# A change to a kernel

A Trainium2 kernel in raw Bass. Each change is traced through the code before it is run; then its result is given, and at the end why.

## The inputs

From the reference program:

~~~python
kernel_name = 'mk_gps_d1_gnn_r8_d19ee9'
~~~

The reference program's inputs, by name, type and shape:

~~~text
x: float32 [2500, 256]
src: int32 [80000]
dst: int32 [80000]
edge_type_8: int32 [80000]
L0_gnn_basis: float32 [4, 256, 256]
L0_gnn_comp: float32 [8, 4]
L0_gnn_loop_weight: float32 [256, 256]
L0_gnn_bias_param: float32 [256]
L0_mix_Wq: float32 [256, 256]
L0_mix_Wkv: float32 [512, 256]
L0_mix_Wproj: float32 [256, 256]
L0_mix_bproj: float32 [256]
L0_ffn_ln1_w: float32 [256]
L0_ffn_ln2_w: float32 [256]
L0_ffn_wq: float32 [256, 256]
L0_ffn_wk: float32 [128, 256]
L0_ffn_wv: float32 [128, 256]
L0_ffn_wo: float32 [256, 256]
L0_ffn_router_w: float32 [8, 256]
L0_ffn_w1: float32 [8, 682, 256]
L0_ffn_w2: float32 [8, 256, 682]
L0_ffn_w3: float32 [8, 682, 256]
~~~

## The kernel

This version passes the check below. Parts that the changes do not touch are left out, as marked.

~~~python
import math
import concourse.bass as bass
import numpy as np
from concourse import mybir
from contextlib import ExitStack
F32, F32R, I32, U32 = mybir.dt.float32, mybir.dt.float32r, mybir.dt.int32, mybir.dt.uint32
ALU, ACT, AX = mybir.AluOpType, mybir.ActivationFunctionType, mybir.AxisListType
P = 128
NODES, C, EDGES = 2500, 256, 80000
K2 = C // P
TILES = math.ceil(NODES / P)
LAST = NODES - (TILES - 1) * P
# ... lines 13 to 24 left out
NE, HID = 8, 682
# ... lines 26 to 44 left out
class Memory:
# ... lines 46 to 51 left out
    def sem(self, name):
        return self.ctx.enter_context(self.nc.semaphore(f"{self.stage}_{name}"))
# ... lines 54 to 69 left out
def stage_projections(nc, t, keep):
    with ExitStack() as ctx:
# ... lines 72 to 91 left out
        const_loaded, pad_zero, x_loaded = m.sem("const_loaded"), m.sem("pad_zero"), m.sem("x_loaded")
        basis_loaded, dense_loaded = m.sem("basis_loaded"), m.sem("dense_loaded")
        stats_step, std_ready = m.sem("stats_step"), m.sem("std_ready")
        mix_step, rel_split, w_hi_ready, w_lo_ready = m.sem("mix_step"), m.sem("rel_split"), m.sem("w_hi_ready"), m.sem("w_lo_ready")
        ones_ready = m.sem("ones_ready")
        xn_ready, transposed, hi_ready, lo_ready = (m.sem(n) for n in ("xn_ready", "transposed", "hi_ready", "lo_ready"))
        chunk_done, h_by_act, h_by_dve = m.sem("chunk_done"), m.sem("h_by_act"), m.sem("h_by_dve")
        h_stored = [m.sem(f"h_stored{s}") for s in range(2)]
        relu_done, k_exp_ready, q_exp_ready = m.sem("relu_done"), m.sem("k_exp_ready"), m.sem("q_exp_ready")
        kv_ready, qb_ready, context_done, context_kept = (m.sem(n) for n in ("kv_ready", "qb_ready", "context_done", "context_kept"))
        block = ctx.enter_context(nc.Block())
        PAIRS = (TILES - 2) // 2
        CHUNKS = 6
# ... lines 105 to 127 left out
        def _(act):
# ... lines 129 to 135 left out
            nc.scalar.activation(w_hi[:, :, H_COLS:WIDE], dense[:, :, :], ACT.Copy).then_inc(w_hi_ready, 1)
            for r in range(RELS):
                act.wait_ge(mix_step, BASES * (r + 1))
                nc.scalar.activation(w_hi[:, :, r * C:(r + 1) * C], rel[:, r % 2, :, :], ACT.Copy).then_inc(w_hi_ready, 1)
            def hi(n, s):
                act.wait_ge(transposed, n + 1)
                nc.scalar.activation(x_hi[s][:, :, :], psum_t[s][:, 0:C].rearrange("p (k c) -> p k c", k=K2), ACT.Copy).then_inc(hi_ready, 1)
# ... lines 143 to 146 left out
            def tile(n, s, use):
                first = isinstance(n, int) and n == 0
                last = isinstance(n, int) and n == TILES - 1
                at = 2 * s
                for j, c in enumerate((0, 2)):
# ... lines 152 to 154 left out
                    nc.scalar.activation(h_out[:, s, c, :], banks[(at + c) % 4][:, :], ACT.Copy).then_inc(h_by_act, 1)
# ... lines 156 to 168 left out
        def _(pe):
# ... lines 170 to 182 left out
            def chunk(n, s, c):
                if not (isinstance(n, int) and n == 0 and c < 4):
                    if c in (0, 4):
                        pe.wait_ge(h_by_act, n * 2 + (c == 4))
                    elif c in (1, 5):
# ... lines 188 to 193 left out
            def tile(n, s, use):
                first = isinstance(n, int) and n == 0
                last = isinstance(n, int) and n == TILES - 1
# ... lines 197 to 220 left out
        def _(dve):
# ... lines 222 to 232 left out
            def normalise(n, s):
                nc.vector.tensor_scalar(xn[:, s, :], residual[:, bass.ds(n, 1), :].rearrange("p a c -> p (a c)"), mv[:, bass.ds(n, 1), 0],
                                        rstd[:, bass.ds(n, 1)], ALU.subtract, ALU.mult).then_inc(xn_ready, 1)
            def lo(n, s):
                dve.wait_ge(hi_ready, n + 1)
                nc.vector.tensor_tensor(x_lo[s][:, :, :], psum_t[s][:, 0:C].rearrange("p (k c) -> p k c", k=K2), x_hi[s][:, :, :].bitcast(F32),
                                        ALU.subtract).then_inc(lo_ready, 1)
            normalise(0, 0)
            dve.wait_ge(w_hi_ready, 1)
            nc.vector.tensor_tensor(w_lo[:, :, H_COLS:WIDE], dense[:, :, :], w_hi[:, :, H_COLS:WIDE].bitcast(F32), ALU.subtract).then_inc(w_lo_ready, 1)
            dve.wait_ge(basis_loaded, 16 * (BASES + 1))
            for r in range(RELS):
# ... lines 245 to 253 left out
                nc.vector.tensor_tensor(w_lo[:, :, r * C:(r + 1) * C], rel[:, r % 2, :, :], w_hi[:, :, r * C:(r + 1) * C].bitcast(F32),
                                        ALU.subtract).then_inc(w_lo_ready, 1)
            def tile(n, s, use):
                first = isinstance(n, int) and n == 0
                last = isinstance(n, int) and n == TILES - 1
# ... lines 259 to 292 left out
def stage_edges(nc, t, keep):
    with ExitStack() as ctx:
# ... lines 295 to 308 left out
        edges_loaded, targets_loaded, iota_made, prep, spread = (m.sem(n) for n in ("edges_loaded", "targets_loaded", "iota_made", "prep", "spread"))
        extremes_ready, worst_found, flag_ready, ready, numbers_stored = (m.sem(n) for n in ("extremes_ready", "worst_found", "flag_ready", "ready", "numbers_stored"))
        slot_filled, gathered, group_used = m.sem("slot_filled"), m.sem("gathered"), m.sem("group_used")
        gather_turns = m.sem("gather_turns")
        wide_ready, wide_used, wide_added = m.sem("wide_ready"), m.sem("wide_used"), m.sem("wide_added")
# ... lines 314 to 369 left out
        def _(dve):
# ... lines 371 to 378 left out
            nc.vector.tensor_tensor(in_window[:, :].rearrange("p (g e) -> p g e", e=GROUP), dst_f[:, :].rearrange("p (g e) -> p g e", e=GROUP),
                                    base_f[:, :].unsqueeze(2).to_broadcast([P, GROUPS, GROUP]), ALU.subtract).then_inc(prep, 1)
# ... lines 381 to 443 left out
def span_order():
    order = [("hot", LOOPED)]
# ... lines 446 to 464 left out
    before = None
    for m in range(SPAN_HEADS):
# ... lines 467 to 479 left out
        for i in range(steps):
# ... lines 481 to 487 left out
            elif m:
# ... lines 489 to 494 left out
def stage_spans(nc, t, keep):
    with ExitStack() as ctx:
# ... lines 497 to 504 left out
        gates_T = late_h[:, :, :].rearrange("p a c -> p (a c)")[0:NE, 0:BANK]
# ... lines 506 to 511 left out
        router = m.sb("router", [P, K2, NE])
        router_hi, router_lo = m.sb("router_hi", [P, K2, NE], F32R), m.sb("router_lo", [P, K2, NE], F32R)
        logits, top, probs_e, index_u = m.sb("logits", [P, SPAN, NE]), m.sb("top", [P, SPAN, NE]), m.sb("probs_e", [P, SPAN, NE]), m.sb("index_u", [P, SPAN, NE], U32)
        index, gates = logits, top
        hit = m.sb("hit", [P, 2, SPAN, NE])
# ... lines 517 to 545 left out
        slot_filled = [m.sem(f"slot_filled{s}") for s in range(RING)]
        gathered = [m.sem(f"gathered{s}") for s in range(RING)]
        gather_turns, hot_ready, summed, added = (m.sem(n) for n in ("gather_turns", "hot_ready", "summed", "added"))
        proj_loaded, v_weights_loaded, weights_loaded, wo_loaded = (
            m.sem(n) for n in ("proj_loaded", "v_weights_loaded", "weights_loaded", "wo_loaded"))
        rope_loaded = m.sem("rope_loaded")
        q_copied, q_turned, q_T_ready, attended, den_step, attn_ready, attn_turned, attn_T_ready, mixed, mix_added = (
            m.sem(n) for n in ("q_copied", "q_turned", "q_T_ready", "attended", "den_step", "attn_ready", "attn_turned", "attn_T_ready", "mixed", "mix_added"))
        ready, cleared, wv_hi_ready, wv_lo_ready = (m.sem(n) for n in ("ready", "cleared", "wv_hi_ready", "wv_lo_ready"))
        agg_turned, agg_added, norm_step, z_ready, squared, h_ready, h_turned, hi_ready, lo_ready, v_done, v_kept = (
            m.sem(n) for n in ("agg_turned", "agg_added", "norm_step", "z_ready", "squared", "h_ready", "h_turned", "hi_ready",
                               "lo_ready", "v_done", "v_kept"))
        late_squared, late_h_ready, late_turned, late_hi_ready, late_lo_ready = (
            m.sem(n) for n in ("late_squared", "late_h_ready", "late_turned", "late_hi_ready", "late_lo_ready"))
        late_stored, logits_done, peak_taken, exps_ready, gates_ready, gates_turned, gates_kept, gates_stored = (
            m.sem(n) for n in ("late_stored", "logits_done", "peak_taken", "exps_ready", "gates_ready", "gates_turned", "gates_kept", "gates_stored"))
        w_hi_ready, w_lo_ready, projected, rotated_ready, doubled, part_hi, part_lo = (
            m.sem(n) for n in ("w_hi_ready", "w_lo_ready", "projected", "rotated_ready", "doubled", "part_hi", "part_lo"))
        max_done, max_free, max_step, turned, maxima_ready = (m.sem(n) for n in ("max_done", "max_free", "max_step", "turned", "maxima_ready"))
        score_done, score_free, probs_free, y_ready, out_done, out_step, out_free = (
            m.sem(n) for n in ("score_done", "score_free", "probs_free", "y_ready", "out_done", "out_step", "out_free"))
# ... lines 567 to 616 left out
        def _(act):
# ... lines 618 to 626 left out
            nc.scalar.activation(mask[:, :], const[:, MASK:MASK + P], ACT.Copy)
            nc.scalar.activation(mask_T[:, :], const[:, MASK_T:MASK_T + P], ACT.Copy)
            nc.scalar.activation(ident_r[:, :], const[:, IDENT:IDENT + P], ACT.Copy).then_inc(ready, 1)
            act.wait_ge(v_weights_loaded, 64)
            nc.scalar.activation(router_hi[:, :, :], router[:, :, :], ACT.Copy)
            nc.scalar.activation(wv_hi[:, :, :], raw_w[:, 0, :, :], ACT.Copy).then_inc(wv_hi_ready, 1)
# ... lines 633 to 636 left out
            def mix(i, s):
                n = i * RING + s
                act.wait_ge(q_turned, n)
                nc.scalar.activation(q_row, row_of(q_all, n), ACT.Copy).then_inc(q_copied, 1)
                act.wait_ge(q_turned, n + 1)
                nc.scalar.activation(q_T, pq[:, 0:C].rearrange("p (k c) -> p k c", k=K2), ACT.Copy).then_inc(q_T_ready, 1)
                act.wait_ge(attn_turned, n + 1)
                nc.scalar.activation(attn_T, pq[:, C:2 * C].rearrange("p (k c) -> p k c", k=K2), ACT.Copy).then_inc(attn_T_ready, 1)
            def split_hi(number, place):
                if number >= 2:
                    act.wait_ge(projected, number - 1)
                nc.scalar.activation(w_hi[number % 2][:, :, :], raw_w[:, place, :, :], ACT.Copy).then_inc(w_hi_ready, 1)
            def parts(number, scale, outputs):
                act.wait_ge(doubled, number + 1)
                for out in outputs:
                    ins = nc.scalar.activation(out, p_b[0:out.shape[0], :], ACT.Copy, scale=scale)
# ... lines 653 to 660 left out
            def take_hi(out, weight, done, ready, j):
                for s in range(2):
                    act.wait_ge(done, j * 2 + s + 1)
                    for k in range(K2):
                        ins = nc.scalar.activation(out[:, k, s * C:(s + 1) * C].rearrange("p (t c) -> p t c", t=2),
                                                   p_max[s][:, :].rearrange("p (t k c) -> p t k c", t=2, k=K2)[:, :, k, :], ACT.Copy, scale=weight[:, k:k + 1])
                    ins.then_inc(ready, 1)
            def keep_values(j):
                act.wait_ge(v_done, j + 1)
                for kv in range(NKV):
                    ins = nc.scalar.activation(v[:, kv, j * SPAN:(j + 1) * SPAN, 0:HD],
                                               p_max[0][:, :].rearrange("p (t a c) -> p t a c", t=SPAN, a=NKV)[:, :, kv, :], ACT.Copy)
# ... lines 673 to 679 left out
            def take_maxima(m):
                act.wait_ge(turned, m + 1)
                nc.scalar.activation(q_max[m % NKV][HD:HD + 2, :], p_b[HD:HD + 2, :], ACT.Copy).then_inc(maxima_ready, 1)
            def keep_sum(m):
                act.wait_ge(probs_free, steps_before(m + 1) + 2)
                act.wait_ge(out_done, m * SPAN)
                nc.scalar.activation(y_T[:, :], p_y[0:HD + 1, :], ACT.Copy).then_inc(y_ready, 1)
# ... lines 687 to 703 left out
            def late_gates(j):
                act.wait_ge(gates_turned, j + 1)
                nc.scalar.activation(gates_T, p_max[1][0:NE, :], ACT.Copy).then_inc(gates_kept, 1)
                act.wait_ge(gates_kept, j + 1)
                act.dma_start(keep["gate_rows"][:, j * BANK:(j + 1) * BANK], gates_T).then_inc(gates_stored, 16)
            over_spans(act, mix, lambda i, s: None, {
                "rope": load_rope, "key_weights": lambda j, kv: split_hi(j * PROJECTIONS + kv, kv * (1 + PER_KV)),
# ... lines 711 to 713 left out
                "weights": lambda m: split_hi(number_of(m), place_of(m)),
# ... lines 715 to 720 left out
        def _(pe):
# ... lines 722 to 849 left out
            def late_logits(j):
                pe.wait_ge(late_lo_ready, j * 2 + 2)
                for n in range(SPAN):
                    tile = slice(n * P, (n + 1) * P)
                    ins = split_product(nc, p_max[0][:, n * NE:(n + 1) * NE], [late_hi[:, k, tile] for k in range(K2)], [late_lo[:, k, tile] for k in range(K2)],
                                        [router_hi[:, k, :] for k in range(K2)], [router_lo[:, k, :] for k in range(K2)], True, True)
                ins.then_inc(logits_done, 1)
            def late_gates(j):
                pe.wait_ge(gates_ready, j + 1)
                for n in range(SPAN):
                    ins = nc.tensor.transpose(p_max[1][0:NE, n * P:(n + 1) * P], gates[:, n, :], ident)
# ... lines 861 to 868 left out
        def _(dve):
# ... lines 870 to 879 left out
            nc.vector.tensor_tensor(router_lo[:, :, :], router[:, :, :], router_hi[:, :, :].bitcast(F32), ALU.subtract)
            nc.vector.tensor_tensor(wv_lo[:, :, :], raw_w[:, 0, :, :], wv_hi[:, :, :].bitcast(F32), ALU.subtract).then_inc(wv_lo_ready, 1)
# ... lines 882 to 913 left out
            def split_lo(number, place):
                dve.wait_ge(w_hi_ready, number + 1)
                nc.vector.tensor_tensor(w_lo[number % 2][:, :, :], raw_w[:, place, :, :], w_hi[number % 2][:, :, :].bitcast(F32), ALU.subtract).then_inc(w_lo_ready, 1)
# ... lines 917 to 946 left out
            def normal(j):
                then(nc.vector.tensor_scalar(value[:, 0, :], mv[:, :, 1], EPS_LN, None, ALU.add))
                root(0)
                for n in range(SPAN):
                    tile = SPAN * j + n
                    nc.vector.tensor_scalar(z[:, tile, :], residual[:, tile, :], mv[:, n, 0:1], inv[:, 0, n:n + 1], ALU.subtract, ALU.mult).then_inc(z_ready, 1)
# ... lines 953 to 963 left out
            def take_lo(out, hi, weight, done, ready, j):
                for s in range(2):
                    dve.wait_ge(done, j * 2 + s + 1)
                    cols = slice(s * C, (s + 1) * C)
                    for k in range(K2):
                        ins = nc.vector.scalar_tensor_tensor(out[:, k, cols].rearrange("p (t c) -> p t c", t=2),
                                                             p_max[s][:, :].rearrange("p (t k c) -> p t k c", t=2, k=K2)[:, :, k, :], weight[:, k:k + 1],
                                                             hi[:, k, cols].bitcast(F32).rearrange("p (t c) -> p t c", t=2), ALU.mult, ALU.subtract)
# ... lines 972 to 975 left out
            def key_low(j, kv):
                dve.wait_ge(part_hi, j * PROJECTIONS + kv + 1)
                x = slice(j * BANK, (j + 1) * BANK)
                nc.vector.tensor_tensor(k_lo[kv][0:HD, x], p_b[0:HD, :], k_hi[kv][0:HD, x].bitcast(F32), ALU.subtract).then_inc(part_lo, 1)
            def query_low(m):
                dve.wait_ge(part_hi, number_of(m) + 1)
                q = q_both[m % NKV]
                nc.vector.scalar_tensor_tensor(q[HD:P, :], p_b[HD:P, :], HD ** -0.5, q[HD:P, :].bitcast(F32), ALU.mult, ALU.subtract).then_inc(part_lo, 1)
# ... lines 984 to 989 left out
            def combine_maxima(m):
                done = m * COMBINE
                dve.wait_ge(max_free, steps_before(m + 1) + 2)
                nc.vector.tensor_reduce(neg_max[:, :], neg[:, m % NKV, :, 0:m // NH + 1], AX.X, ALU.min).then_inc(max_step, 1)
                dve.wait_ge(max_step, done + 1)
                nc.vector.tensor_copy(neg_hi[:, :], neg_max[:, :]).then_inc(max_step, 1)
                dve.wait_ge(max_step, done + 2)
                dve.wait_ge(turned, m)
                nc.vector.tensor_copy(columns[:, :, HD], neg_hi[:, :].bitcast(F32)).then_inc(max_step, 1)
                nc.vector.tensor_tensor(columns[:, :, HD + 1], neg_max[:, :], neg_hi[:, :].bitcast(F32), ALU.subtract).then_inc(max_step, 1)
            def add_output(m, half):
                for n in range(2 * half, 2 * half + 2):
                    done = m * SPAN + (n + 1)
                    one = inverse[:, n % 2:n % 2 + 1]
                    dve.wait_ge(out_done, done)
                    nc.vector.reciprocal(one, outs[n % 2][:, C:C + 1]).then_inc(out_step, 1)
                    dve.wait_ge(out_step, done)
                    row = z[:, SPAN * (m // NH) + n, :]
                    nc.vector.scalar_tensor_tensor(row, outs[n % 2][:, 0:C], one, row, ALU.mult, ALU.add).then_inc(out_free, 1)
            def late_value(j):
                dve.wait_ge(late_squared, SPAN * (j + 1))
                then(nc.vector.tensor_scalar(value[:, 2, :], mean_sq[:, 1, :], 1.0 / C, EPS_RMS, ALU.mult, ALU.add))
                dve.wait_ge(out_free, SPAN * NH * (j + 1) + 2)
                span = slice(SPAN * j, SPAN * (j + 1))
                nc.vector.tensor_tensor(residual[:, span, :], residual[:, span, :], z[:, span, :], ALU.add)
            def late_rows(j):
                root(2)
                scaled_rows(j, 2, late_h, late_h_ready)
            def spread(rows):
                return rows.unsqueeze(2).to_broadcast([P, SPAN, NE])
            def late_peak(j):
                dve.wait_ge(logits_done, j + 1)
                logit = p_max[0][:, 0:SPAN * NE].rearrange("p (t e) -> p t e", e=NE)
                then(nc.vector.tensor_reduce(peak[:, :], logit, AX.X, ALU.max))
                nc.vector.tensor_tensor(logits[:, :, :], logit, spread(peak[:, :]), ALU.subtract).then_inc(peak_taken, 1)
            def late_pick(j):
                dve.wait_ge(exps_ready, j + 1)
                then(nc.vector.tensor_reduce(total[:, :], probs_e[:, :, :], AX.X, ALU.add))
                then(nc.vector.reciprocal(scale[:, :], total[:, :]))
                then(nc.vector.tensor_tensor(probs_e[:, :, :], probs_e[:, :, :], spread(scale[:, :]), ALU.mult))
                for n in range(SPAN):
                    ins = nc.vector.max(top[:, n, :], probs_e[:, n, :])
                then(ins)
                for n in range(SPAN):
                    ins = nc.vector.max_index(index_u[:, n, :], top[:, n, :], probs_e[:, n, :])
                then(ins)
                nc.vector.tensor_copy(index[:, :, :], index_u[:, :, :])
                then(nc.vector.tensor_tensor(total[:, :], top[:, :, 0], top[:, :, 1], ALU.add))
                then(nc.vector.tensor_scalar(total[:, :], total[:, :], 1e-9, None, ALU.add))
                then(nc.vector.reciprocal(scale[:, :], total[:, :]))
                then(nc.vector.tensor_tensor(pair[:, :, :], top[:, :, 0:2], scale[:, :].unsqueeze(2).to_broadcast([P, SPAN, 2]), ALU.mult))
                for one in range(2):
                    ins = nc.vector.tensor_tensor(hit[:, one, :, :], spread(index[:, :, one]), window_iota[:, 0:NE].unsqueeze(1).to_broadcast([P, SPAN, NE]), ALU.is_equal)
                then(ins)
                for one in range(2):
                    ins = nc.vector.tensor_tensor(hit[:, one, :, :], hit[:, one, :, :], spread(pair[:, :, one]), ALU.mult)
                then(ins)
                nc.vector.tensor_tensor(gates[:, :, :], hit[:, 0, :, :], hit[:, 1, :, :], ALU.add).then_inc(gates_ready, 1)
            over_spans(dve, mix, sum_, {
                "hot": lambda g: make_hot(g // RING, g % RING), "sum": lambda g: add_sum(g // RING, g % RING),
                "key_weights": lambda j, kv: split_lo(j * PROJECTIONS + kv, kv * (1 + PER_KV)), "sums": add_sums, "normal": normal,
                "value_2": second_value, "h": h_rows, "h_lo": lambda j: take_lo(h_lo, h_hi, norm_w, hi_ready, lo_ready, j),
                "key_project": key_project, "key_double": key_low,
                "weights": lambda m: split_lo(number_of(m), place_of(m)), "project": lambda m: rotate(number_of(m)),
                "double": query_low, "maxima": maxima, "combine": combine_maxima, "out": add_output,
                "late_value": late_value, "late_rows": late_rows, "late_lo": lambda j: take_lo(late_lo, late_hi, norm2_w, late_hi_ready, late_lo_ready, j),
                "late_logits": late_peak, "late_pick": late_pick})
CHUNKS = HID // P
REST = HID - CHUNKS * P
REST_SHARE = P // REST
REST_GROUPS = math.ceil(NE / REST_SHARE)
TOKENS = 500
ROUNDS = NODES // TOKENS
GROUP_STEPS = ROUNDS * CHUNKS
def stage_experts(nc, t, keep):
    with ExitStack() as ctx:
        m = Memory(nc, ctx, "experts")
        h_hi, h_lo, acc_T = keep["h_hi"], keep["h_lo"], keep["acc_T"]
        raw_up, raw_down = m.sb("raw_up", [P, 2, K2, CHUNKS * P]), m.sb("raw_down", [P, CHUNKS, C])
        up_hi, up_lo = ([m.sb(f"up_{x}{s}", [P, 2, K2, CHUNKS * P], F32R) for s in range(2)] for x in ("hi", "lo"))
        down_hi, down_lo = ([m.sb(f"down_{x}{s}", [P, CHUNKS, C], F32R) for s in range(2)] for x in ("hi", "lo"))
        gate = m.sb("gate", [P, 2, NODES])
        hidden = m.sb("hidden", [P, 3, TOKENS])
# ... lines 1073 to 1078 stand in the diff
        one_done, three_done, silu_done, multiplied, gated, hi_done, lo_done, down_done, round_done, acc_added = (
            m.sem(n) for n in ("one_done", "three_done", "silu_done", "multiplied", "gated", "hi_done", "lo_done", "down_done", "round_done", "acc_added"))
        block = ctx.enter_context(nc.Block())
        TAIL = REST_GROUPS * ROUNDS
        MAIN = NE * GROUP_STEPS
        def over_groups(eng, group, tail):
            group(0, 0, 0)
            with eng.Fori(0, (NE - 2) // 2) as i:
                group(i * 2 + 1, 1, i)
                group(i * 2 + 2, 0, i + 1)
            group(NE - 1, 1, NE // 2 - 1)
            tail()
        def over_rounds(eng, g, round_):
            round_(g, g * GROUP_STEPS, 0, 0)
            with eng.Fori(1, ROUNDS) as r:
                round_(g, g * GROUP_STEPS + r * CHUNKS, r * TOKENS, r)
        def steps_of_tail():
            for n in range(TAIL):
                yield n, MAIN + n, n % CHUNKS, (n // ROUNDS) % 2, n % ROUNDS * TOKENS
        @block.sync
# ... lines 1099 to 1105 stand in the diff
                if isinstance(g, int) and g == 0:
                    load_tokens(TOKENS, NODES, tokens_loaded[1])
                if not (isinstance(g, int) and g <= 1):
                    sp.wait_ge(gated, (g - 1) * GROUP_STEPS)
                sp.dma_start(gate[:, s, :], keep["gate_rows"][bass.ds(g, 1), 0:NODES].rearrange("a n -> (a n)").partition_broadcast(P)).then_inc(gates_loaded[s], 16)
# ... lines 1111 to 1117 stand in the diff
                    sp.wait_ge(gated, (NE - 1) * GROUP_STEPS if j == 0 else MAIN + (j - 1) * ROUNDS)
                    for e in range(REST_SHARE):
                        top = P if e == REST_SHARE - 1 else (e + 1) * REST
                        expert = min(j * REST_SHARE + e, NE - 1)
                        sp.dma_start(gate[e * REST:top, s, :], keep["gate_rows"][expert, 0:NODES].partition_broadcast(top - e * REST)).then_inc(gates_loaded[s], 16)
            def load_tokens(start, end, loaded):
                for tensor, name in ((h_hi, "tokens_hi"), (h_lo, "tokens_lo")):
                    sp.dma_start(tensor[:, :, start:end].bitcast(F32), keep[name][:, :, start:end]).then_inc(loaded, 16)
            load_tokens(0, TOKENS, tokens_loaded[0])
            over_groups(sp, load, tail)
# ... lines 1128 to 1133 stand in the diff
                pool.sem_inc(split_turns, 1)
# ... lines 1135 to 1141 stand in the diff
                                        ALU.subtract).then_inc(weights_ready, 1)
            def tail():
                for j in range(REST_GROUPS):
                    split(NE + j, j % 2, 1)
# ... lines 1146 to 1151 stand in the diff
                    act.wait_ge(lo_done, n - 1)
                nc.scalar.activation(hidden[:, q % 3, :], psum_1[q % 3][:, 0:TOKENS], ACT.Silu).then_inc(silu_done, 1)
            def hi(n, q):
                act.wait_ge(gated, n + 1)
                if not (isinstance(n, int) and n < CHUNKS):
                    act.wait_ge(down_done, n - (CHUNKS - 1))
                nc.scalar.activation(hid_hi[:, q, :], hidden[:, q % 3, :], ACT.Copy).then_inc(hi_done, 1)
            def step(n, q):
                silu(n, q)
                if not (isinstance(n, int) and n == 0):
                    hi(n - 1, (q - 1) % CHUNKS)
            def tail():
                for _, n, q, _, _ in steps_of_tail():
                    step(n, q)
                hi(MAIN + TAIL - 1, CHUNKS - 1)
            def group(g, s, uses):
                over_rounds(act, g, lambda g, n, col, r: [step(n + c, c) for c in range(CHUNKS)])
            over_groups(act, group, tail)
        @block.tensor
        def _(pe):
            def up(n, q, s, c, col):
                if not (isinstance(n, int) and n < 2):
                    pe.wait_ge(multiplied, n - 1)
                cols, x = slice(c * P, (c + 1) * P), bass.ds(col, TOKENS)
                for w, (bank, done) in enumerate(((psum_1, one_done), (psum_3, three_done))):
                    split_product(nc, bank[q % 3][:, 0:TOKENS], [up_hi[s][:, w, k, cols] for k in range(K2)], [up_lo[s][:, w, k, cols] for k in range(K2)],
                                  [h_hi[:, k, x] for k in range(K2)], [h_lo[:, k, x] for k in range(K2)], True, True).then_inc(done, 1)
            def down(n, q, s, c, first, last, rounds):
                pe.wait_ge(lo_done, n + 1)
                if first and not (isinstance(rounds, int) and rounds == 0):
                    pe.wait_ge(acc_added, rounds)
                for k in range(K2):
                    rows = slice(k * P, (k + 1) * P)
                    ins = split_product(nc, psum_o[k][:, 0:TOKENS], [down_hi[s][:, c, rows]], [down_lo[s][:, c, rows]],
                                        [hid_hi[:, q, :]], [hid_lo[:, q, :]], first, last)
                ins.then_inc(down_done, 1)
                if last:
# ... lines 1189 to 1195 stand in the diff
                    for c in range(CHUNKS):
                        up(n + c, c, s, c, col)
                        if c >= 2:
                            down(n + (c - 2), c - 2, s, c - 2, c == 2, False, g * ROUNDS + r)
                        elif not (isinstance(n, int) and n == 0):
                            before = (1 - s) if isinstance(r, int) else s
                            down(n + (c - 2), CHUNKS - 2 + c, before, CHUNKS - 2 + c, False, c == 1, None)
                over_rounds(pe, g, round_)
            def tail():
                def tail_down(n):
                    if n < 0:
                        down(MAIN + n, CHUNKS + n, 1, CHUNKS + n, False, n == -1, None)
                    else:
# ... lines 1209 to 1215 stand in the diff
                tail_down(TAIL - 1)
            over_groups(pe, group, tail)
        @block.vector
        def _(dve):
            def add(rounds, col):
                dve.wait_ge(round_done, rounds + 1)
                for k in range(K2):
                    place = acc_T[:, k, bass.ds(col, TOKENS)]
                    ins = nc.vector.tensor_tensor(place, place, psum_o[k][:, 0:TOKENS], ALU.add)
                ins.then_inc(acc_added, 1)
            def lo(n, q):
                dve.wait_ge(hi_done, n + 1)
                nc.vector.tensor_tensor(hid_lo[:, q, :], hidden[:, q % 3, :], hid_hi[:, q, :].bitcast(F32), ALU.subtract).then_inc(lo_done, 1)
            def step(n, q, s, col):
                here = hidden[:, q % 3, :]
                dve.wait_ge(silu_done, n + 1)
                dve.wait_ge(three_done, n + 1)
                nc.vector.tensor_tensor(here, here, psum_3[q % 3][:, 0:TOKENS], ALU.mult).then_inc(multiplied, 1)
                dve.wait_ge(multiplied, n + 1)
                nc.vector.tensor_tensor(here, here, gate[:, s, bass.ds(col, TOKENS)], ALU.mult).then_inc(gated, 1)
                if not (isinstance(n, int) and n == 0):
                    lo(n - 1, (q - 1) % CHUNKS)
            def group(g, s, uses):
                dve.wait_ge(gates_loaded[s], uses * 16 + 16)
                def round_(g, n, col, r):
                    for c in range(CHUNKS):
                        if c == 2 and not (isinstance(n, int) and n == 0):
                            if isinstance(r, int):
                                add(g * ROUNDS - 1, NODES - TOKENS)
                            else:
                                add(g * ROUNDS + r - 1, col - TOKENS)
                        step(n + c, c, s, col)
                over_rounds(dve, g, round_)
            def tail():
                for i, n, q, s, col in steps_of_tail():
                    if i % ROUNDS == 0:
                        dve.wait_ge(gates_loaded[s], 16 * (NE // 2) + 16 * REST_SHARE * (i // ROUNDS // 2 + 1))
                    if i == 2:
                        add(NE * ROUNDS - 1, NODES - TOKENS)
                    if i >= 3:
                        add(NE * ROUNDS + i - 3, (i - 3) % ROUNDS * TOKENS)
                    step(n, q, s, col)
# ... lines 1258 to 1263 stand in the diff
def stage_output(nc, t, keep, out):
    with ExitStack() as ctx:
        m = Memory(nc, ctx, "output")
        residual, const, acc_T = keep["residual"], keep["const"], keep["acc_T"]
        part = [m.sb(f"part{s}", [P, K2, P]) for s in range(2)]
        rows = m.sb("rows", [P, 2, C])
        psum = [m.ps(f"turned{s}") for s in range(2)]
        part_ready, turned, rows_ready = m.sem("part_ready"), m.sem("turned"), m.sem("rows_ready")
        stored = [m.sem(f"stored{s}") for s in range(2)]
        block = ctx.enter_context(nc.Block())
        PAIRS = TILES // 2 - 1
        def over(eng, tile):
            tile(0, 0, 0, P)
            tile(1, 1, 0, P)
            with eng.Fori(1, PAIRS) as i:
                tile(i * 2, 0, i, P)
                tile(i * 2 + 1, 1, i, P)
            tile(TILES - 2, 0, PAIRS, P)
            tile(TILES - 1, 1, PAIRS, LAST)
        def opens(n):
            return isinstance(n, int) and n < 2
        @block.scalar
        def _(act):
            def tile(n, s, use, tall):
                if not opens(n):
                    act.wait_ge(turned, n - 1)
                nc.scalar.activation(part[s][:, :, 0:tall], acc_T[:, :, bass.ds(n * P, tall)], ACT.Copy).then_inc(part_ready, 1)
            over(act, tile)
        @block.tensor
        def _(pe):
            def tile(n, s, use, tall):
                pe.wait_ge(part_ready, n + 1)
                if not opens(n):
                    pe.wait_ge(rows_ready, n - 1)
                for k in range(K2):
                    ins = nc.tensor.transpose(psum[s][0:tall, k * P:(k + 1) * P], part[s][:, k, 0:tall], const[:, IDENT:IDENT + P])
                ins.then_inc(turned, 1)
            over(pe, tile)
        @block.vector
        def _(dve):
            def tile(n, s, use, tall):
                dve.wait_ge(turned, n + 1)
                if not opens(n):
                    dve.wait_ge(stored[s], use * 16)
                nc.vector.tensor_tensor(rows[0:tall, s, :], residual[0:tall, bass.ds(n, 1), :].rearrange("p a c -> p (a c)"), psum[s][0:tall, 0:C],
                                        ALU.add).then_inc(rows_ready, 1)
            over(dve, tile)
        @block.sync
        def _(sp):
            def tile(n, s, use, tall):
                sp.wait_ge(rows_ready, n + 1)
                sp.dma_start(out[bass.ds(n * P, tall), :], rows[0:tall, s, :]).then_inc(stored[s], 16)
            over(sp, tile)
            for s in range(2):
                sp.wait_ge(stored[s], 16 * (TILES // 2))
def program(nc, t, out):
    with ExitStack() as ctx:
        m = Memory(nc, ctx, "kept")
        keep = {"residual": m.sb("residual", [P, TILES, C]), "const": m.sb("const", [P, CONSTANTS]),
                "q_all": m.sb("q_all", [P, TILES, C]),
                "h_rows": nc.dram_tensor("h_rows", (PADDED, H_COLS), F32, kind="Internal").ap(),
                "tokens_hi": nc.dram_tensor("tokens_hi", (P, K2, PADDED), F32, kind="Internal").ap(),
                "tokens_lo": nc.dram_tensor("tokens_lo", (P, K2, PADDED), F32, kind="Internal").ap(),
                "row_numbers": nc.dram_tensor("row_numbers", (P, COLUMNS), I32, kind="Internal").ap(),
                "gate_rows": nc.dram_tensor("gate_rows", (NE, PADDED), F32, kind="Internal").ap()}
        keep["h_table"] = keep["h_rows"].rearrange("n (r c) -> (n r) c", r=RELS)
        keep["z"] = keep["q_all"]
        with ExitStack() as nodes:
            m = Memory(nc, nodes, "nodes")
            keep.update(context=m.sb("context", [P, K2, P + 4]))
            stage_projections(nc, t, keep)
            keep.update(agg_T=m.sb("agg_T", [P, K2, PADDED + WINDOW]), in_window=m.sb("in_window", [P, COLUMNS]),
                        base=m.sb("base", [P, GROUPS], I32), window_iota=m.sb("window_iota", [P, WINDOW]),
                        rows=m.sb("rows", [P, RING, GROUP, C]), slots=[m.sb(f"slot{s}", [P, GROUP], I32) for s in range(RING)])
            stage_edges(nc, t, keep)
            stage_spans(nc, t, keep)
        with ExitStack() as inner:
            m = Memory(nc, inner, "tokens")
            keep.update(h_hi=m.sb("h_hi", [P, K2, NODES], F32R), h_lo=m.sb("h_lo", [P, K2, NODES], F32R))
            keep["acc_T"] = keep["z"][:, :, :].rearrange("p t c -> p (t c)")[:, 0:K2 * NODES].rearrange("p (k n) -> p k n", k=K2)
            stage_experts(nc, t, keep)
            stage_output(nc, t, keep, out)
def attention_arrays(a):
# ... lines 1347 to 1351 left out
    up = np.stack([w1, w3], axis=1)
    whole = CHUNKS * P
    rest_up = np.zeros((REST_GROUPS, 2, C, P), up.dtype)
    rest_down = np.zeros((REST_GROUPS, P, C), w2.dtype)
    for e in range(NE):
# ... lines 1357 to 1394 left out
    return run(nc, [arrays], core_ids=[0]).results[0]["out"]
~~~

## The check

Each version is built for the chip and then run in the instruction-level simulator with its race detector on. The run must end, and the outputs must be finite and agree with the reference within bounds. A version can fail by a data race, a semaphore race, a deadlock, NaN or inf, wrong values, a read of memory that it has not written, or a refusal by the build. The simulator fills memory that was never written with NaN and refuses most reads of bytes that still belong to an earlier tile. The race detector takes semaphore waits and drains, with what follows from them, as order. Queue order serves between TensorE's matmuls and transposes, except in the row-tile case below; on another engine it does not order a compute instruction's write after an earlier compute instruction's read, whatever the distance. It also counts as data races, when nothing orders them, two engines on one PSUM bank and 32-partition quadrant, reads included; two matmuls from different row tiles of one tiling mode into one bank and quadrant; and two Pool instructions in which different Q7 cores both read or both write the same 16 partitions, the cores being counted from each operand's start partition. A wait on an engine's compute instruction covers its earlier compute instructions. Most reads of SBUF or PSUM bytes last written under another tensor's name are refused, padding included.

## Change 1, to the kernel above

~~~diff
--- before.py
+++ after.py
@@ -1073,6 +1073,7 @@
         hid_hi, hid_lo = m.sb("hid_hi", [P, CHUNKS, TOKENS], F32R), m.sb("hid_lo", [P, CHUNKS, TOKENS], F32R)
         psum_1, psum_3 = [m.ps(f"one{s}") for s in range(3)], [m.ps(f"three{s}") for s in range(3)]
         psum_o = [m.ps(f"out{k}") for k in range(K2)]
+        first_hi_ready, first_ready = m.sem("first_hi_ready"), m.sem("first_ready")
         tokens_loaded = [m.sem(f"tokens_loaded{s}") for s in range(2)]
         raw_loaded, split_turns, split_hi, weights_ready, acc_zero = (m.sem(n) for n in ("raw_loaded", "split_turns", "split_hi", "weights_ready", "acc_zero"))
         gates_loaded = [m.sem(f"gates_loaded{s}") for s in range(2)]
@@ -1099,7 +1100,8 @@
         def _(sp):
             def load(g, s, uses):
                 if not (isinstance(g, int) and g == 0):
-                    sp.wait_ge(weights_ready, g)
+                    sp.wait_ge(first_ready, 2)
+                    sp.wait_ge(weights_ready, g - 1)
                 for w in range(2):
                     sp.dma_start(raw_up[:, w, :, :], t["up_T"][bass.ds(g, 1), w].rearrange("g (k p) n -> p (g k) n", p=P)).then_inc(raw_loaded, 16)
                 sp.dma_start(raw_down[:, :, :], t["down_T"][bass.ds(g, 1)].rearrange("g (k p) n -> p (g k) n", p=P)).then_inc(raw_loaded, 16)
@@ -1111,7 +1113,7 @@
             def tail():
                 for j in range(REST_GROUPS):
                     g, s = NE + j, j % 2
-                    sp.wait_ge(weights_ready, g)
+                    sp.wait_ge(weights_ready, g - 1)
                     for w in range(2):
                         sp.dma_start(raw_up[:, w, :, 0:P], t["rest_up_T"][j, w].rearrange("(k p) n -> p k n", p=P)).then_inc(raw_loaded, 16)
                     sp.dma_start(raw_down[:, 0, :], t["rest_down_T"][j]).then_inc(raw_loaded, 16)
@@ -1128,6 +1130,8 @@
         @block.gpsimd
         def _(pool):
             def split(g, s, chunks):
+                if isinstance(g, int) and g == 0:
+                    return
                 pool.wait_ge(raw_loaded, g * 48 + 48)
                 if not (isinstance(g, int) and g <= 1):
                     pool.wait_ge(down_done, (g - 1) * GROUP_STEPS if not isinstance(g, int) or g <= NE else MAIN + (g - NE - 1) * ROUNDS)
@@ -1135,7 +1139,7 @@
                 cols = slice(0, chunks * P)
                 nc.gpsimd.tensor_copy(up_hi[s][:, :, :, cols], raw_up[:, :, :, cols])
                 nc.gpsimd.tensor_copy(down_hi[s][:, 0:chunks, :], raw_down[:, 0:chunks, :]).then_inc(split_hi, 1)
-                pool.wait_ge(split_hi, g + 1)
+                pool.wait_ge(split_hi, g)
                 for w in range(2):
                     nc.gpsimd.tensor_tensor(up_lo[s][:, w, :, cols], raw_up[:, w, :, cols], up_hi[s][:, w, :, cols].bitcast(F32), ALU.subtract)
                 nc.gpsimd.tensor_tensor(down_lo[s][:, 0:chunks, :], raw_down[:, 0:chunks, :], down_hi[s][:, 0:chunks, :].bitcast(F32),
@@ -1146,6 +1150,9 @@
             over_groups(pool, lambda g, s, uses: split(g, s, CHUNKS), tail)
         @block.scalar
         def _(act):
+            act.wait_ge(raw_loaded, 48)
+            nc.scalar.activation(up_hi[0][:, :, :, :], raw_up[:, :, :, :], ACT.Copy).then_inc(first_hi_ready, 1)
+            nc.scalar.activation(down_hi[0][:, :, :], raw_down[:, :, :], ACT.Copy).then_inc(first_hi_ready, 1)
             def silu(n, q):
                 act.wait_ge(one_done, n + 1)
                 if not (isinstance(n, int) and n < 2):
@@ -1189,7 +1196,10 @@
                     pe.wait_ge(down_done, n + 1)
                     pe.sem_inc(round_done, 1)
             def group(g, s, uses):
-                pe.wait_ge(weights_ready, g + 1)
+                if isinstance(g, int) and g == 0:
+                    pe.wait_ge(first_ready, 2)
+                else:
+                    pe.wait_ge(weights_ready, g)
                 def round_(g, n, col, r):
                     if isinstance(g, int) and g == 0:
                         pe.wait_ge(tokens_loaded[0 if isinstance(r, int) else 1], 32)
@@ -1209,7 +1219,7 @@
                         down(MAIN + n, n % CHUNKS, (n // ROUNDS) % 2, 0, True, True, NE * ROUNDS + n)
                 for i, n, q, s, col in steps_of_tail():
                     if i % ROUNDS == 0:
-                        pe.wait_ge(weights_ready, NE + i // ROUNDS + 1)
+                        pe.wait_ge(weights_ready, NE + i // ROUNDS)
                     up(n, q, s, 0, col)
                     tail_down(i - 2)
                 tail_down(TAIL - 2)
@@ -1258,6 +1268,10 @@
                 lo(MAIN + TAIL - 1, CHUNKS - 1)
                 for i in range(TAIL - 3, TAIL):
                     add(NE * ROUNDS + i, i % ROUNDS * TOKENS)
+            dve.wait_ge(first_hi_ready, 1)
+            nc.vector.tensor_tensor(up_lo[0][:, :, :, :], raw_up[:, :, :, :], up_hi[0][:, :, :, :].bitcast(F32), ALU.subtract).then_inc(first_ready, 1)
+            dve.wait_ge(first_hi_ready, 2)
+            nc.vector.tensor_tensor(down_lo[0][:, :, :], raw_down[:, :, :], down_hi[0][:, :, :].bitcast(F32), ALU.subtract).then_inc(first_ready, 1)
             nc.vector.memset(acc_T[:, :, :], 0.0).then_inc(acc_zero, 1)
             dve.wait_ge(acc_zero, 1)
             over_groups(dve, group, tail)
~~~

### Trace

1. The diff, hunk by hunk.
- 1073: two new semaphores, `first_hi_ready` and `first_ready`.
- 1099 and 1111: `sp` load gates become `first_ready >= 2` plus `weights_ready >= g - 1`, and `g - 1` in the tail. They guard `raw_up` and `raw_down`.
- 1128: `split` on Pool returns for the integer g == 0.
- 1135: `split_hi` wait goes from g + 1 to g.
- 1146: ACT copies raw weights into `up_hi[0]` and `down_hi[0]`.
- 1189 and 1209: PE waits `first_ready` for group 0, `weights_ready >= g` later, `NE + i // ROUNDS` in the tail.
- 1258: DVE computes `up_lo[0]` and `down_lo[0]` before the `acc_T` memset.

2. Constants. HID = 682 gives CHUNKS = 5, REST = 42, REST_SHARE = 3 and REST_GROUPS = 3. ROUNDS = 5, GROUP_STEPS = 25, MAIN = 200, TAIL = 15. Groups run 0, then the loop gives 1..6 (i = 0..2), then 7, then tail groups 8, 9 and 10.

3. Start-up: is there a cycle? `sp` issues `load_tokens(0, TOKENS, ...)`, then `load(0,0,0)`, which has no wait before the three weight DMAs. Each adds 16, so `raw_loaded` reaches 48. ACT waits `raw_loaded, 48` and runs two copies, so `first_hi_ready` becomes 1 and then 2. DVE waits 1, then 2, and raises `first_ready` to 2. PE and the second `sp` load wait for 2. ACT's first block depends on nothing from PE or DVE, and DVE's only on ACT. The `gates_loaded` wait comes after, inside `group`, and load(0) issues that gate DMA with no further wait. The chain is acyclic.

4. Could `raw_loaded >= 48` be met by increments of a later load? Load 1 starts after `sp.wait_ge(first_ready, 2)`, which follows ACT's wait. Only load 0's three DMAs can count to 48, so full completion of each is implied. The Trainium skill's DMA page says that only the full 16 of each transfer means landed data; 48 out of a possible 48 is exactly that.

5. Group 0 data. `raw_up` and `raw_down` are fully written by load 0, as the Pool copies with chunks = 5 previously required. ACT writes the whole of `up_hi[0]` (2 x 2 x 640 per partition) and `down_hi[0]` (5 x 256). DVE reads `up_hi[0]` after `first_hi_ready` 1 and `down_hi[0]` after 2. ACT is strict FIFO and each increment sits on its producing copy, so 1 can only be the up copy. PE's `first_ready >= 2` covers both DVE results directly, and ACT's through DVE's waits. Nothing in slot 0 is read before its write.

6. Does load 1 overwrite raw bytes still being read? Readers of load 0 are two ACT copies and two DVE subtractions. `first_ready` 2 comes from the last DVE one, which began after ACT's second increment. All four have ended before the DMA. The added `weights_ready, g - 1` is 0 here and passes at once; the loop already forms a register value of the same kind in `(g - 1) * GROUP_STEPS` at i = 0.

7. Pool counts. Split 1: waits `raw_loaded` 96 (loads 0 and 1), its down_done gate, being in the loop with g = 1, is 0; it writes slot 1, raises `split_hi` to 1 and waits g = 1, so its own hi copies have completed before the lo subtractions. `weights_ready` becomes 1. In general split g gives `weights_ready` = g. Load 2 waits 1: split 1 has read raw. Middle, load 4: waits 3, after split 3. Last main, load 7: waits 6. Tail load j = 0, g = 8: waits 7; j = 2, g = 10: waits 9. Each load sees the preceding split finished.

8. Had the old `split_hi` value stayed at g + 1, Pool would stall; the new `pool.wait_ge(split_hi, g)` matches the one missing increment. `split_turns` is also raised one time fewer, but no printed line of this stage waits on it.

9. Slot 0 reuse at split 2. Earlier accesses are ACT's writes, DVE's reads of `up_hi[0]` and `down_hi[0]` and writes of `up_lo[0]` and `down_lo[0]`, and PE's reads for steps 0..24. Pool waits `down_done` >= 25, meaning the down of step 24 has completed. PE finishes matmuls in program order, so group 0's up matmuls are finished too. PE started behind `first_ready` 2, so ACT and DVE accesses are ordered before Pool transitively. Split 8 waits 175, the end of group 6 in slot 0; split 9 waits MAIN + 0 = 200, group 7's end in slot 1; split 10 waits 205.

10. PE gates. Group 1 waits `weights_ready` 1, group 7 waits 7. Tail i = 0 waits 8, i = 5 waits 9, i = 10 waits 10. The final Pool count is 10, so the last wait is reachable, and each value names the right split. The wait for group 0 takes the static branch because `over_groups` calls `group(0, 0, 0)` with a Python integer, and so does Pool's early return.

11. Are the new operands legal? ACT and DVE may both read and write SBUF. ACT writing F32R through Copy and DVE subtracting a bitcast F32 into F32R both occur in `split_lo` and the `w_hi` copies. One difference stands out: the Pool code split the up subtraction over `w`, whereas DVE takes `[:, :, :, :]` at once. Does that exceed a pattern? The skill's DVE page on scalar operands and state names tensor_tensor's layout as three 3-D patterns, and partitions are counted apart as active channels. The free dims are 2, 2, 640: three, and contiguous over the full tile, so mergeable as well. All start at partition 0, so no differing quadrants arise.

12. Other neighbours. The memset of `acc_T` follows the DVE block and its own wait `acc_zero, 1` stays; only DVE touches `acc_T` in this stage. ACT's new copies do not touch `hidden` or PSUM, so `silu(0, 0)` behind them meets no shared bytes. Added SBUF: none. Two semaphores are added in a stage that uses about thirty.

13. Values: group 0 gets hi + lo from the same formula, rounding by ACT rather than Pool, and lo is computed from the hi actually stored, so the split remains consistent.

14. Forecast: no fault was found. The riskiest access is load 1's DMA over `raw_up` and `raw_down` while ACT and DVE had been reading them; `sp.wait_ge(first_ready, 2)` closes it. The slot 0 rewrite by Pool closes by `down_done >= 25` behind PE's `first_ready` wait. The remaining doubt is the builder's acceptance of the three-free-dim DVE operand. The version should pass.

Verdict before the run: it passes the check (chance of passing: 91 in 100).

### Result

The version passed the check.

## Why change 1 passed

A near version failed with a data race:

~~~text
RaceCondition: Single-core race (core 0)
WRITE(experts_raw_up) without proper synchronization with prior op WRITE(experts_raw_up) that updates experts_raw_loaded to 16, but this WRITE only waited on experts_raw_loaded >= 0. Both are SDMA packets (numbered per (queue, engine) ring, over the whole run, in the order their producers registered them): prior is packets on HWDGE queue of SP (qSPDynamicHW) engines 0,1,2,3,4,5,6,7,8,9,10,11,12,13,14,15 (#154 on engine 0); current is packets on HWDGE queue of SP (qSPDynamicHW) engines 0,1,2,3,4,5,6,7,8,9,10,11,12,13,14,15 (#160 on engine 0): same ring (engine 0), but no packet from #154 up to  [cut]
[cut]
~~~

From that version to this one:

~~~diff
--- before.py
+++ after.py
@@ -1100,7 +1100,6 @@
         def _(sp):
             def load(g, s, uses):
-                if isinstance(g, int) and g == 1:
+                if not (isinstance(g, int) and g == 0):
                     sp.wait_ge(first_ready, 2)
-                elif not (isinstance(g, int) and g == 0):
                     sp.wait_ge(weights_ready, g - 1)
                 for w in range(2):
~~~

The easiest place to break was the reload of `raw_up` and `raw_down` for group 1. Load 0 has no gate. ACT's copies and DVE's subtractions then read these buffers, and Pool no longer handles group 0, so `weights_ready` says nothing about it. For g = 1 the wait `weights_ready, g - 1` is `>= 0` and holds nothing.

What protects the bytes is `sp.wait_ge(first_ready, 2)`. DVE raises the second count after both `first_hi_ready` counts, and ACT began only after `raw_loaded, 48`. The value 2 therefore stands for load 0 landed and all four readers finished.

The near version kept that wait, but under `isinstance(g, int) and g == 1`. `over_groups` calls `group(i * 2 + 1, 1, i)` inside `Fori`, so group 1 carries a loop value, not a Python integer, and the branch is never taken. Load 1 fell to the `elif` with `weights_ready >= 0`. The message names the write to `experts_raw_up` following an earlier write to it, with only `experts_raw_loaded >= 0` waited on; the pair is likely load 0 and load 1. The checker's rule that waits give order decides the case. The DMA page of the Trainium skill agrees that one queue does not order two DMAs.

On a chip. No chip run of this version is shown, and a pass in the simulator leaves that open.

The trace in hindsight. The forecast was right. Step 6 decided it: it found `weights_ready, g - 1` to be 0 for load 1 and closed the overwrite by the second `first_ready` count, with step 4 covering the landed data. Step 10 noted the static branch for group 0 on PE and Pool; the trace did not ask what the same test would do at g = 1 on `sp`, and the passing code needs no such test.

Step 12 is false: "a stage that uses about thirty". The stage had 19 semaphores (2 + 5 + 2 + 10) and now has 21.

The result settles the doubt of steps 11 and 14: the build accepts the DVE operand with free dims 2, 2, 640. No step rested on left-out lines.

To carry over. When the first pass of a reused buffer moves to other engines, check that the next load waits for the new readers, and that its gate is not hidden behind an `isinstance(g, int)` test for a trip that runs inside `Fori`.
